# A change to a kernel

A Trainium2 kernel in Tile. Each change is traced through the code before it is run; then its result is given, and at the end why.

## The inputs

From the reference program:

~~~python
kernel_name = 'mk_perceiver_d1_seqx_r4_2cb2ee'
~~~

The reference program's inputs, by name, type and shape:

~~~text
x: float32 [16, 64, 1024]
ctx_4096: float32 [16, 1024, 1024]
L0_xattn_Wq: float32 [1024, 1024]
L0_xattn_Wk: float32 [1024, 256]
L0_xattn_Wv: float32 [1024, 256]
L0_xattn_Wo: float32 [1024, 1024]
L0_attn_wq: float32 [1024, 1024]
L0_attn_bq: float32 [1024]
L0_attn_wk: float32 [1024, 256]
L0_attn_bk: float32 [256]
L0_attn_wv: float32 [1024, 256]
L0_attn_bv: float32 [256]
L0_ffn_w_gate: float32 [2752, 1024]
L0_ffn_w_up: float32 [2752, 1024]
L0_ffn_w_down: float32 [1024, 2752]
L0_ffn_s_gate: float32 [1]
L0_ffn_s_up: float32 [1]
L0_ffn_s_down: float32 [1]
~~~

## The kernel

This version passes the check below. Parts that the changes do not touch are left out, as marked.

~~~python
import math
from contextlib import ExitStack
import numpy as np
import concourse.bass as bass
import concourse.tile as tile
from concourse import bass_isa, mybir
from concourse.masks import make_identity
from concourse._compat import with_exitstack
F32 = mybir.dt.float32
BF = mybir.dt.bfloat16
F8 = mybir.dt.float8e4
AF = mybir.ActivationFunctionType
ALU = mybir.AluOpType
AX = mybir.AxisListType
PSUM = bass.MemoryType.PSUM
DRAM = bass.MemoryType.DRAM
P = 128
DIM = 1024
B = 16
NQ = 64
NK = 1024
NT = B * NQ // P
KC = DIM // P
HD = 32
KVD = 256
INTER = 2752
NCH = 8
CW = INTER // NCH
NIC = (INTER + P - 1) // P
LAST = INTER - (NIC - 1) * P
NW = INTER * DIM
EPS = 1e-5
SCALE = HD ** -0.5
SQRT7 = math.sqrt(7.0)
MAGIC = 12582912.0
ARENA = 201.125
# ... lines 37 to 58 left out
):
    nc = tc.nc
    const = ctx.enter_context(tc.tile_pool(name="const", bufs=1))
    small = ctx.enter_context(tc.tile_pool(name="small", bufs=6))
    arenap = ctx.enter_context(tc.tile_pool(name="arena", bufs=1))
    ps_t = ctx.enter_context(tc.tile_pool(name="ps_t", bufs=1, space=PSUM))
    ps_m = ctx.enter_context(tc.tile_pool(name="ps_m", bufs=1, space=PSUM))
    ps_w_closed = ExitStack()
    ps_w = ps_w_closed.enter_context(tc.tile_pool(name="ps_w", bufs=1, space=PSUM))
    turns = {"t": 0, "m": 0, "four": 0}
    def t_tile(shape, dtype, name, n=None):
        turns["t"] ^= 1
        n = turns["t"] if n is None else n
        return ps_t.tile(shape, dtype, tag=f"t{n}", name=name)
    def m_tile(name):
        turns["m"] ^= 1
        return ps_m.tile([P, 512], F32, tag=f"m{turns['m']}", name=name)
    def four_tile(name):
        turns["four"] = (turns["four"] + 1) % 4
        if turns["four"] < 2:
            return ps_m.tile([P, 512], F32, tag=f"m{turns['four']}", name=name)
        return t_tile([P, 512], F32, name, turns["four"] - 2)
    def bank(n, name):
        if n == 2:
            return t_tile([P, 512], F32, name, 1)
        return ps_m.tile([P, 512], F32, tag=f"m{n}", name=name)
    arena = arenap.tile([P, int(ARENA * 256)], F32, name="arena")
    def place(kb, shape, dtype=F32):
        first, n = round(kb * 256), math.prod(shape) * mybir.dt.size(dtype)
        a = arena[:, first : first + (n + 3) // 4]
        if dtype != F32:
            a = a.bitcast(dtype)
        a = a[:, : math.prod(shape)]
        if len(shape) > 1:
            names = [f"a{i}" for i in range(len(shape))]
            sizes = dict(zip(names[1:], shape[1:]))
            a = a.rearrange(f"p ({' '.join(names)}) -> p {' '.join(names)}", **sizes)
        return a
    class Ring:
        def __init__(self, *kbs):
            self.kbs, self.n = kbs, 0
        def next(self, shape, dtype=F32):
            kb = self.kbs[self.n % len(self.kbs)]
            self.n += 1
            return place(kb, shape, dtype)
    ident = const.tile([P, P], F32, name="ident")
    make_identity(nc, ident)
    ident_b = const.tile([P, P], BF, name="ident_b")
    neg_half = const.tile([P, 1], F32, name="neg_half")
    nc.gpsimd.memset(neg_half, -0.5)
    ones = const.tile([P, HD], F32, name="ones")
    nc.vector.memset(ones, 1.0)
    pick = const.tile([P, 2, HD], F32, name="pick")
# ... lines 112 to 114 left out
    minus = const.tile([P, P], BF, name="minus")
    nc.vector.memset(minus, -1.0)
    bq_sb = const.tile([P, 8], F32, name="bq_sb")
    bk_sb = const.tile([P, 2], F32, name="bk_sb")
    asum = const.tile([P, 3, 2 * NCH], F32, name="asum")
    tot = const.tile([P, 3], F32, name="tot")
    wmean = const.tile([P, 3], F32, name="wmean")
    inverse = const.tile([P, 3], F32, name="inverse")
    magic = const.tile([P, 2], F32, name="magic")
    for i, c in enumerate((MAGIC, -MAGIC)):
        nc.vector.memset(magic[:, i : i + 1], c)
    wscale = const.tile([P, 3], F32, name="wscale")
    beta = const.tile([P, NT], F32, name="beta")
    cgate = const.tile([P, NT], F32, name="cgate")
    cup = const.tile([P, NT], F32, name="cup")
    dram = ctx.enter_context(tc.tile_pool(name="dram", bufs=1, space=DRAM))
    ternary = [
        [dram.tile([P, INTER], F8, name=f"ternary{m}_{c}") for c in range(NCH)] for m in range(2)
    ]
    ternary_d = dram.tile([NCH, P, INTER], F8, name="ternary2")
    ternary.append([ternary_d[c] for c in range(NCH)])
    spilled = [dram.tile([P, DIM], F32, name=f"spilled{t}") for t in range(NT)]
    results = [dram.tile([P, DIM], F32, name=f"results{t}") for t in range(NT - 2)]
    tops2 = [dram.tile([2, 2048], F32, name=f"tops2_{i}") for i in range(2)]
    tops = [dram.tile([1, 1024], F32, name=f"tops{i}") for i in range(2)]
    def layernorm(dst, src, name):
        made = []
        return [
            lambda: made.append(layernorm_scale(src, name)),
            lambda: nc.vector.tensor_scalar(
                dst, src, made[0][0][:, 0:1], made[0][1], ALU.subtract, ALU.mult
            ),
        ]
    def layernorm_scale(src, name):
        stats = small.tile([P, 2, 6], F32, tag="stats", name=f"st_{name}")
        for i in range(2):
            nc.vector.bn_stats(stats[:, i, :], src[:, bass.ts(i, 512)])
        mv = small.tile([P, 2], F32, tag="mv", name=f"mv_{name}")
        nc.vector.bn_aggr(mv, stats.rearrange("p a b -> p (a b)"))
        ve = small.tile([P, 1], F32, tag="ve", name=f"ve_{name}")
        nc.vector.tensor_scalar_add(ve, mv[:, 1:2], EPS)
        rstd = small.tile([P, 1], F32, tag="rstd", name=f"rs_{name}")
        nc.gpsimd.tensor_tensor(rstd, ve, neg_half, ALU.pow)
        return mv, rstd
    early = [place(16 * half, [4, 2, 2, 4, NQ]) for half in range(2)]
    two_tiles = [place(4 * i, [2, 2, 4 * NQ]) for i in range(2)]
    two_outputs = [place(4 * i, [2, 4, 2, NQ]) for i in range(2)]
    outputs = [place(8 + 4 * t if t < 6 else 4 * (t - 6), [2, 4, P]) for t in range(NT)]
    qa = [place(16 * g, [B * 4 * NQ]) for g in range(2)]
    queries = [a.rearrange("p (b r q) -> p b r q", r=4, q=NQ) for a in qa]
# ... lines 165 to 180 left out
    def load_x(dst, t):
        nc.sync.dma_start(dst, x[bass.ts(t, P), :])
    def load(src):
        st = stream.next([KC, 512])
        nc.sync.dma_start(st, src)
        return st
    def load_queries(st, src, engine, pieces):
        n = 4 // pieces
        for i in range(pieces):
            engine.dma_start(st[:, i * n : (i + 1) * n], src[:, i * n : (i + 1) * n])
        return st
    def matmul_steps(out, lhsT, rhs, done, pieces=2):
        made = []
        def piece(i):
            if i == 0:
                made.append(out())
            for k in range(i * KC // pieces, (i + 1) * KC // pieces):
                nc.tensor.matmul(
                    made[0], lhsT=lhsT(k), rhs=rhs(k), start=(k == 0), stop=(k == KC - 1)
                )
            if i == pieces - 1:
                done(made[0])
        return [lambda i=i: piece(i) for i in range(pieces)]
    wkvs = place(96, [KC, 512])
    first = stream.next([KC, 512])
    for k in range(KC):
        nc.sync.dma_start(first[:, k, :], ctxT[0, 0, :, k, :])
        nc.scalar.dma_start(wkvs[:, k, :], wkv[:, k, :])
    nc.scalar.copy(ident_b, ident)
    for t in range(NT // 2):
        load_x(x1[t], t)
    wqs = [load_queries(place(144, [4, KC, P]), wq[0], nc.sync, 2)]
    second = load(ctxT[0, 1])
    wqs.append(load_queries(place(160, [4, KC, P]), wq[1], nc.sync, 1))
    for t in range(NT // 2, NT):
        load_x(x1[t], t)
    for i, s in enumerate((sg, su, sd)):
        nc.sync.dma_start(wscale[:, i : i + 1], s.to_broadcast([P, 1]))
    nc.sync.dma_start(bq_sb, bq)
    nc.sync.dma_start(bk_sb, bk)
    def transposed(dst, xn, name, tile, engines):
        for i in range(2):
            tp = tile(f"{name}_{i}")
            tp = tp.rearrange("p (k q) -> p k q", k=4)
            for k in range(4):
                nc.tensor.transpose(tp[:, k, :], xn[:, bass.ts(i * 4 + k, P)], ident)
            if engines[i] == "act":
                nc.scalar.copy(dst[i], tp)
            else:
                nc.vector.tensor_copy(dst[i], tp)
    def tt_tile(name):
        return t_tile([P, 512], F32, name)
    n1T = [[place(kb + 8 * i, [4, 512]) for i in range(2)] for kb in (48, 64)]
    n1s = x1
    def transpose1(t):
        cols = bass.ts(t % 4, P)
        dst = [a[:, :, cols] for a in n1T[t // 4]]
        transposed(dst, n1s[t], f"n1p_{t}", tt_tile, ("act", "act"))
    def query(half, g, r, xT):
        dst = early[half][:, :, g, :, r, :]
        return matmul_steps(
            lambda: m_tile(f"q_{half}_{g}_{r}"),
            lambda k: wqs[g][:, r, k, :],
            lambda k: xT[k // 4][:, k % 4, :],
            lambda ps: nc.scalar.mul(
                dst, ps.rearrange("p (t b q) -> p t b q", b=2, q=NQ), SCALE
            ),
        )
    ctx_halves = {(0, 0): first, (0, 1): second}
    def load_context(b, h):
        ctx_halves[b, h] = load(ctxT[b, h])
    def project(b):
# ... lines 253 to 255 left out
        def keys(h, g):
            return matmul_steps(
                lambda: m_tile(f"k_{b}_{h}_{g}"),
                lambda k: wkvs[:, k, bass.ts(g, P)],
                lambda k: ctx_halves[b, h][:, k, :],
                lambda ps: nc.scalar.copy(kT[:, g, bass.ts(h, 512)], ps),
            )
        def values(h, kt):
            ps = m_tile(f"v_{b}_{h}_{kt}")
            for k in range(KC):
                nc.tensor.matmul(
                    ps[:, :KVD],
                    lhsT=ctx_halves[b, h][:, k, bass.ts(kt, P)],
                    rhs=wkvs[:, k, KVD:],
                    start=(k == 0),
                    stop=(k == KC - 1),
                )
            nc.scalar.copy(v[:, h * 4 + kt, :], ps[:, :KVD])
# ... lines 274 to 277 left out
    def weight_sums():
        b11, b21 = (wkvs[:, 4 * i : 4 * i + 4, 0:P] for i in range(2))
        b12, b22 = (wkvs[:, 4 * i : 4 * i + 4, P : 2 * P] for i in range(2))
        s, t, z7, z4 = (w_sums[:, i] for i in range(4))
        nc.vector.tensor_tensor(s, b11, b12, ALU.subtract)
        nc.vector.tensor_tensor(z7, b12, b22, ALU.subtract)
        nc.vector.tensor_tensor(t, b22, s, ALU.add)
        nc.vector.tensor_tensor(z4, b21, t, ALU.subtract)
    def quarter(b, h, i):
        return ctxT[b, h, :, 4 * i : 4 * i + 4, :]
    def begin_chain(b):
        nc.sync.dma_start(chained, quarter(b, 1, 0))
    def begin_pair(b):
        nc.sync.dma_start(paired, quarter(b, 1, 0))
    def add_to_chain(b, h, i):
        nc.gpsimd.dma_start(chained, quarter(b, h, i), accum_op=ALU.add)
    def add_to_pair(b):
        nc.gpsimd.dma_start(paired, quarter(b, 0, 0), accum_op=ALU.add)
    later = []
    def project_fast(b):
# ... lines 298 to 300 left out
        held = {}
# ... lines 302 to 309 left out
            def piece(i):
                if i == 0 and first:
                    held[n] = bank(n, f"{name}_{b}")
                for k in (2 * i, 2 * i + 1):
                    nc.tensor.matmul(
                        held[n],
                        lhsT=weights[:, k, :],
                        rhs=what()[:, k, :],
                        start=(first and k == 0),
                        stop=(k == 3),
                        skip_group_check=not first,
                    )
                if i == 1:
                    done(held[n])
            return [lambda: piece(0), lambda: piece(1)]
        def values(h, kts, n):
            def piece(i):
                if i == 0:
                    held[n] = bank(n, f"v_{b}_{h}_{kts[0]}")
                at, half = divmod(i, 2)
                for k in range(4 * half, 4 * half + 4):
                    nc.tensor.matmul(
                        held[n][:, bass.ts(at, KVD)],
                        lhsT=ctx_halves[b, h][:, k, bass.ts(kts[at], P)],
                        rhs=wkvs[:, k, KVD:],
                        start=(k == 0),
                        stop=(k == KC - 1),
                    )
                if i == 2 * len(kts) - 1:
                    nc.scalar.copy(
                        v[:, h * 4 + kts[0] : h * 4 + kts[-1] + 1, :],
                        held[n].rearrange("p (k c) -> p k c", c=KVD)[:, : len(kts)],
                    )
            return [lambda i=i: piece(i) for i in range(2 * len(kts))]
        def copy(out):
            return lambda ps: nc.scalar.copy(out, ps)
        def after_z7(ps):
            nc.vector.tensor_tensor(k21, ps, k12, ALU.subtract)
            nc.gpsimd.tensor_tensor(k22, k21, k22, ALU.subtract)
        z5 = product("z5", z_bank, s, lambda: chained, copy(k22))
        p1 = product("p1", x_bank, b11, lambda: whole(0, 0), copy(k12))
# ... lines 351 to 369 left out
    def project_first(kT, v):
        keys = [m_tile(f"k_first_{g}") for g in range(2)]
        vs = [ps_w.tile([P, 2, 2, 256], F32, tag=f"w{h}", name=f"v_first_{h}") for h in range(2)]
        for k in range(KC):
            for g in range(2):
                nc.tensor.matmul(
# ... lines 376 to 378 left out
                    start=(k == 0),
                    stop=(k == KC - 1),
                )
            for kt in range(4):
                nc.tensor.matmul(
# ... lines 384 to 386 left out
                    start=(k == 0),
                    stop=(k == KC - 1),
                )
        for g in range(2):
# ... lines 391 to 394 left out
    HALF = INTER // 2
    pieces_of_w = [(m, c) for m in range(3) for c in range(2 * NCH)]
    loaded = []
    def half_of(a, c):
        return a[:, (c % 2) * HALF : (c % 2 + 1) * HALF]
    def weight_source(m, c):
        whole = wd_flat[c // 2] if m == 2 else (wg, wu)[m][c // 2].rearrange("p k o -> p (k o)")
        return half_of(whole, c)
    def load_piece(i):
        if i < 2 * len(pieces_of_w):
            m, c = pieces_of_w[i % len(pieces_of_w)]
            st = ws_ring.next([HALF])
            nc.sync.dma_start(st, weight_source(m, c))
            loaded.append((i, m, c, st))
    def treat_piece():
# ... lines 410 to 412 left out
        if i < len(pieces_of_w):
            nc.scalar.activation(st, st, AF.Abs, accum_out=asum[:, m, c : c + 1])
        else:
            nc.scalar.activation(
                st, st, AF.Identity, scale=inverse[:, m : m + 1], bias=magic[:, 0:1]
# ... lines 418 to 423 left out
    def thresholds():
        nc.vector.tensor_reduce(tot, asum, AX.X, ALU.add)
        nc.gpsimd.partition_all_reduce(wmean, tot, P, bass_isa.ReduceOp.add)
    def thresholds_end():
        nc.vector.tensor_scalar_mul(wmean, wmean, 1.0 / NW)
        nc.vector.tensor_scalar_add(inverse, wmean, EPS)
        nc.vector.reciprocal(inverse, inverse)
        nc.vector.tensor_tensor(wscale, wscale, wmean, ALU.mult)
        for i in range(2):
            load_piece(len(pieces_of_w) + i)
    def in_parts(to, m):
        rest = small.tile([P, 32], F32, tag="rest")
        rest = rest[:, : math.prod(m.shape[1:])].rearrange("p (a b) -> p a b", b=m.shape[2])
        nc.vector.tensor_copy(to[:, :, :, 0], m)
        nc.vector.tensor_tensor(rest, m, to[:, :, :, 0], ALU.subtract)
        nc.vector.tensor_copy(to[:, :, :, 1], rest)
        nc.vector.tensor_tensor(to[:, :, :, 2], rest, to[:, :, :, 1], ALU.subtract)
    class Unit:
        def __init__(self, n, kT, v):
            self.n, self.b, self.g, self.kT, self.v = n, n // 2, n % 2, kT, v
            self.pts = []
        def by_key(self, i):
            ws = [
                ps_w.tile([P, 2, 2, 256], F32, tag=f"w{h}", name=f"t_{self.n}_{i}_{h}")
                for h in range(2)
            ]
            for a in range(2):
                for jj in range(4):
                    rows = bass.ts(jj, HD)
                    nc.tensor.matmul(
                        ws[jj // 2][:, jj % 2, a, :],
                        lhsT=self.kT[rows, self.g, bass.ts(i * 2 + a, P)],
                        rhs=two_tiles[self.b // 2 % 2][rows, self.g, self.b % 2, :],
                        start=True,
                        stop=True,
                    )
            pt = p_ring.next([4, 2, 256])
            self.pts.append(pt)
            for turn in range(2):
                mine, other = turn, 1 - turn
                nc.scalar.copy(pt[:, 2 * mine : 2 * mine + 2], ws[mine])
                m = most[:, bass.ts(other, 512)].rearrange("p (j c) -> p j c", j=2)
                w = ws[other]
                if i == 0:
                    nc.vector.tensor_reduce(m, w.rearrange("p j a c -> p j c a"), AX.X, ALU.max)
                else:
                    for a in range(2):
                        nc.vector.tensor_tensor(m, w[:, :, a], m, ALU.max)
        def reduce(self):
            nc.vector.transpose(blocks, most)
            top = small.tile([P, HD], F32, tag="top", name=f"top_{self.n}")
            nc.vector.tensor_reduce(
                top, blocks.rearrange("p (b k) -> p b k", k=HD), AX.X, ALU.max
            )
            for i in range(4):
                nc.vector.transpose(quarters[0:HD, i, :], top[bass.ts(i, HD), :])
            nc.vector.tensor_reduce(
                turned_top[0:HD], quarters[0:HD].rearrange("p i q -> p q i"), AX.X, ALU.max
            )
        def spread(self):
            row = tops[self.n % 2]
            nc.sync.dma_start(row.rearrange("o (n c) -> (o n) c", n=HD), turned_top[0:HD])
            nc.sync.dma_start(shift_by, tops[self.n % 2].to_broadcast([P, 1024]))
        def exponentials(self, i):
            pt = self.pts[i]
            by = shift_by.rearrange("p (j c) -> p j c", j=4)[:, :, None, :]
            nc.vector.tensor_tensor(pt, pt, by.to_broadcast([P, 4, 2, 256]), ALU.subtract)
            nc.scalar.activation(pt, pt, AF.Exp)
        def sums(self, i):
            pt = self.pts[i]
            if i == 0:
                nc.gpsimd.tensor_tensor(acc, pt[:, :, 0], pt[:, :, 1], ALU.add)
            else:
                for a in range(2):
                    nc.gpsimd.tensor_tensor(acc, acc, pt[:, :, a], ALU.add)
        def values(self, waves):
            if waves[0] == 0:
                self.po = t_tile([P, 512], F32, f"o_{self.n}", 0)
            for i in waves:
                for a in range(2):
                    kt = i * 2 + a
                    for jj in range(4):
                        nc.tensor.matmul(
                            self.po[bass.ts(jj, HD), 0:256],
                            lhsT=self.v[:, kt, bass.ts(self.g * 4 + jj, HD)],
                            rhs=self.pts[i][:, jj, a, :],
                            start=(kt == 0),
                            stop=(kt == 7),
                        )
        def finish(self):
            for jj in range(4):
                nc.tensor.matmul(
                    self.po[bass.ts(jj, HD), 256:512],
                    lhsT=ones,
                    rhs=acc[:, jj, :],
                    start=True,
                    stop=True,
                )
        def quotients(self):
            nc.vector.reciprocal(rs, self.po[:, 256:512])
            view = two_outputs[self.b // 2 % 2][:, self.g]
            split = lambda a: a.rearrange("p (r q) -> p r q", q=NQ)
            if self.b % 2 == 0:
                nc.vector.tensor_tensor(aside[self.g], self.po[:, 0:256], rs, ALU.mult)
            else:
                nc.vector.tensor_tensor(
                    view[:, :, 1, :], split(self.po[:, 0:256]), split(rs), ALU.mult
                )
                nc.gpsimd.tensor_copy(view[:, :, 0, :], split(aside[self.g]))
    wos = []
    def project_out(t, h):
        cols = bass.ts(h, 512)
        return matmul_steps(
            lambda: m_tile(f"wo_{t}_{h}"),
            lambda k: outputs[t][:, k // 4, k % 4, :],
            lambda k: wos[h][:, k, :],
            lambda ps: nc.vector.tensor_tensor(xs[t][:, cols], ps, xs[t][:, cols], ALU.add),
            pieces=4,
        )
# ... lines 543 to 556 left out
    bv_sb = place(192.75, [KVD])
    wkvs2 = place(32, [KC, 512])
    wqs2 = []
    swap = [(i + HD // 2) % HD for i in range(HD)]
    def norm2(t):
        n2s[t] = n2_ring.next([DIM])
        for step in layernorm(n2s[t], xs[t], f"n2_{t}"):
            step()
    def transpose2(t, tile):
        half, tl = t // 4, t % 4
        cols = bass.ts(tl, P)
        transposed([a[:, :, cols] for a in n2T[half]], n2s[t], f"n2p_{t}", tile, ("act", "dve"))
    def rotary(dst, ps, bias):
        split = lambda a: a.rearrange("p (b q) -> p b q", q=NQ)
        cos, sin = (
            rope_sb[:, None, i * NQ : (i + 1) * NQ].to_broadcast([P, 8, NQ]) for i in range(2)
        )
        biased, turned = biased_ring.next([512]), turned_ring.next([512])
        nc.scalar.activation(biased, ps, AF.Identity, bias=bias)
        nc.vector.stream_shuffle(turned, biased, swap)
        nc.vector.tensor_tensor(split(turned), split(turned), sin, ALU.mult)
        nc.gpsimd.tensor_tensor(split(biased), split(biased), cos, ALU.mult)
        nc.gpsimd.tensor_tensor(dst, split(biased), split(turned), ALU.add)
    def project2(half, tile):
        bs = slice(half * 8, half * 8 + 8)
        def chunk(name, dst, w, col, bias):
            return matmul_steps(
                lambda: tile(f"{name}_{half}"),
                lambda k: w(k, col),
                lambda k: n2T[half][k // 4][:, k % 4, :],
                lambda ps: rotary(dst, ps, bias),
            )
        def values(tl):
            ps = tile(f"v2_{half}_{tl}")
            for k in range(KC):
                nc.tensor.matmul(
                    ps[:, :KVD],
                    lhsT=n2T[half][k // 4][:, k % 4, bass.ts(tl, P)],
                    rhs=wkvs2[:, k, KVD:],
                    start=(k == 0),
                    stop=(k == KC - 1),
                )
            nc.vector.tensor_tensor(v2[:, half * 4 + tl, :], ps[:, :KVD], bv_sb, ALU.add)
# ... lines 600 to 613 left out
                )
        return steps
    class Tile2:
        def __init__(self, t, w):
            self.t, self.w = t, w
        def by_key(self):
            t = self.t
            s = self.w.rearrange("p j (g c) -> p j g c", g=2)
            for g in range(2):
                for b2 in range(2):
                    for jj in range(4):
                        rows = bass.ts(jj, HD)
                        b = 2 * t + b2
                        nc.tensor.matmul(
                            s[bass.ts(b2, NQ), jj, g, :],
                            lhsT=kT2[rows, g, b, :],
                            rhs=qa[g][rows, bass.ts(b, 256)],
                            start=True,
                            stop=True,
                        )
            self.p = p2_ring.next([4, 2, 256])
            self.flat = self.p.rearrange("p j g c -> p (j g c)")
            for i in range(2):
                nc.scalar.copy(
                    self.flat[:, bass.ts(i, 1024)],
                    self.w[:, 2 * i : 2 * i + 2].rearrange("p j c -> p (j c)"),
                )
            self.top = small.tile([P, 2 * HD], F32, tag="top2", name=f"top2_{t}")
        def maxima(self, i):
            cols = bass.ts(i, 1024)
            nc.vector.transpose(blocks2[:, cols], self.flat[:, cols])
            nc.vector.tensor_reduce(
                self.top[:, bass.ts(i, HD)],
                blocks2[:, cols].rearrange("p (b k) -> p b k", k=HD),
                AX.X,
                ALU.max,
            )
        def row(self):
            for q in range(4):
                for i in range(2):
                    nc.vector.transpose(
                        quarters2[0:HD, q // 2 * 2 + i, q % 2, :],
                        self.top[bass.ts(q, HD), bass.ts(i, HD)],
                    )
            nc.vector.tensor_reduce(
                turned2[0:HD], quarters2[0:HD].rearrange("p n q c -> p n c q"), AX.X, ALU.max
            )
            rows = tops2[self.t % 2]
            nc.sync.dma_start(
                rows.rearrange("b (i p c) -> p (b i) c", i=2, c=HD), turned2[0:HD]
            )
            for b2 in range(2):
                nc.sync.dma_start(
                    shift2[bass.ts(b2, NQ)], rows[b2 : b2 + 1].to_broadcast([NQ, 2048])
                )
        def subtract(self):
            nc.vector.tensor_tensor(self.flat, self.flat, shift2, ALU.subtract)
        def exponentials(self):
            nc.scalar.activation(self.flat, self.flat, AF.Exp, scale=SCALE)
        def values(self):
            t, p, w = self.t, self.p, self.w
            for g in range(2):
                for jj in range(4):
                    for b2 in range(2):
                        rows = bass.ts(b2, NQ)
                        nc.tensor.matmul(
                            w[bass.ts(jj, HD), b2, bass.ts(g, 256)],
                            lhsT=v2[rows, t, bass.ts(g * 4 + jj, HD)],
                            rhs=p[rows, jj, g, :],
                            start=True,
                            stop=True,
                        )
            for g in range(2):
                for jj in range(4):
                    for b2 in range(2):
                        rows = bass.ts(b2, NQ)
                        nc.tensor.matmul(
                            w[bass.ts(jj, HD), 2 + b2, 0:256],
                            lhsT=pick[rows, g, :],
                            rhs=p[rows, jj, g, :],
                            start=(g == 0),
                            stop=(g == 1),
                        )
            for b2 in range(2):
                nc.scalar.copy(
                    oS[:, :, :, b2, :], w[:, b2].rearrange("p (g r q) -> p g r q", g=2, q=NQ)
                )
            nc.scalar.copy(
                sS.rearrange("p r b q -> p b r q"),
                w[:, 2:4, 0:256].rearrange("p b (r q) -> p b r q", q=NQ),
            )
        def finish(self):
            t, w = self.t, self.w
            flat = lambda a: a.rearrange("p b q -> p (b q)")
            for r in range(4):
                nc.tensor.transpose(w[:, 2, bass.ts(r, P)], flat(sS[:, r]), ident)
            for g in range(2):
                for r in range(4):
                    nc.tensor.transpose(w[:, g, bass.ts(r, P)], flat(oS[:, g, r]), ident)
            rt = small.tile([P, 4, 4, 2], F32, tag="rt", name=f"rt_{t}")
            nc.vector.reciprocal(
                rt, w[:, 2].rearrange("p (r j c) -> p r j c", r=4, j=4)[:, :, :, 0:2]
            )
            done = oS.rearrange("p g r b q -> p g (r b q)")
            for g in range(2):
                nc.vector.tensor_tensor(
                    done[:, g].rearrange("p (j r d) -> p r j d", j=4, r=4),
                    w[:, g].rearrange("p (r j d) -> p r j d", r=4, j=4),
                    rt[:, :, :, g : g + 1].to_broadcast([P, 4, 4, HD]),
                    ALU.mult,
                )
            nc.gpsimd.tensor_tensor(xs[t], xs[t], done.rearrange("p g c -> p (g c)"), ALU.add)
    xn3_at, xq_at = 180, 166
    xqT = [
        place(kb, [KC, P], BF)
        for kb in (176, 178, 193.75, 195.75, 168.5, 170.5, 93.9375, 28)
    ]
    inter = [
        place(kb, [INTER]) for kb in (48, 58.75, 69.5, 80.25, 0, 10.75, 136, 146.75)
    ]
    wb_ring = Ring(32, 34.6875, 37.375, 40.0625, 91.25, 42.75)
    relu_ring = Ring(45.4375, 192.25, 199.625)
    prod_ring = Ring(172.5, 174)
    wds = [place(112 + c if c < 16 else 6 + c, [DIM], F8) for c in range(NIC)]
    q_ring = Ring(157.5, 162.875)
    qT_ring = Ring(48, 59)
    xq3 = {}
    wbs = {}
    def quantize(t):
        xn = place(xn3_at, [DIM])
        statistics, normalize = layernorm(xn, xs[t], f"n3_{t}")
        b = beta[:, t : t + 1]
        rb = small.tile([P, 1], F32, tag="rb", name=f"rb_{t}")
        def magnitude():
            normalize()
            nc.vector.tensor_reduce(b, xn, AX.X, ALU.add, apply_absolute_value=True)
        def scaled():
            nc.vector.tensor_scalar_mul(b, b, 1.0 / DIM)
            nc.vector.tensor_scalar_add(rb, b, EPS)
            nc.vector.reciprocal(rb, rb)
            nc.vector.tensor_scalar(xn, xn, SQRT7, rb, ALU.mult, ALU.mult)
        def rounded():
            nc.vector.tensor_scalar(xn, xn, -8.0, 7.0, ALU.max, ALU.min)
            xq3[t] = place(xq_at, [DIM], BF)
            nc.vector.tensor_scalar(xq3[t], xn, MAGIC, MAGIC, ALU.add, ALU.subtract)
            nc.gpsimd.tensor_tensor(cgate[:, t : t + 1], b, wscale[:, 0:1], ALU.mult)
            nc.gpsimd.tensor_tensor(cup[:, t : t + 1], b, wscale[:, 1:2], ALU.mult)
        return [statistics, magnitude, scaled, rounded]
    def transpose3(t):
        tp = t_tile([P, KC, P], BF, f"xqp_{t}")
        for k in range(KC):
            nc.tensor.transpose(tp[:, k, :], xq3[t][:, bass.ts(k, P)], ident_b)
        nc.scalar.copy(xqT[t], tp)
    def fetch(n):
        wbs[n] = []
        for i in range(2):
            q = wb_ring.next([KC, CW], F8)
            queue = nc.sync if n < 3 else nc.gpsimd
            queue.dma_start(q.rearrange("p k o -> p (k o)"), ternary[i][n % NCH])
            wbs[n].append(q)
    def gate_up(n, t, banks, scalar=False):
        c = n % NCH
        relu, prod = relu_ring.next([CW]), prod_ring.next([CW])
        for i in range(2):
            ps = banks(i)
            for k in range(KC):
                nc.tensor.matmul(
                    ps[:, :CW],
                    lhsT=xqT[t][:, k, :],
                    rhs=wbs[n][i][:, k, :],
                    start=(k == 0),
                    stop=(k == KC - 1),
                )
            if i == 0:
                nc.scalar.activation(relu, ps[:, :CW], AF.Relu, scale=cgate[:, t : t + 1])
        if scalar:
            nc.scalar.activation(prod, ps[:, :CW], AF.Copy, scale=cup[:, t : t + 1])
            nc.scalar.activation(relu, relu, AF.Square)
            nc.gpsimd.tensor_tensor(inter[t][:, bass.ts(c, CW)], prod, relu, ALU.mult)
            return
        nc.vector.scalar_tensor_tensor(
            prod, ps[:, :CW], cup[:, t : t + 1], relu, ALU.mult, ALU.mult
        )
        nc.gpsimd.tensor_tensor(inter[t][:, bass.ts(c, CW)], prod, relu, ALU.mult)
    cos_down, q8, qTs = {}, {}, {}
    def quantize8(t):
        gamma = small.tile([P, 1], F32, tag="gamma", name=f"gamma_{t}")
        rg = small.tile([P, 1], F32, tag="rg", name=f"rg_{t}")
        def magnitude():
            nc.vector.tensor_reduce(gamma, inter[t], AX.X, ALU.max, apply_absolute_value=True)
            nc.vector.tensor_scalar_add(rg, gamma, EPS)
            nc.vector.reciprocal(rg, rg)
        def scale():
            nc.vector.tensor_scalar(inter[t], inter[t], 127.0, rg, ALU.mult, ALU.mult)
        def rounded():
            q8[t] = q_ring.next([INTER], BF)
            nc.vector.tensor_scalar(q8[t], inter[t], MAGIC, MAGIC, ALU.add, ALU.subtract)
            co = small.tile([P, 1], F32, tag="co", name=f"co_{t}")
            nc.vector.tensor_scalar(co, gamma, 1.0 / 127.0, wscale[:, 2:3], ALU.mult, ALU.mult)
            cos_down[t] = co
        return [magnitude, scale, rounded]
    def fetch_down():
        wd_rows = ternary_d.rearrange("c p f -> (c p f)").rearrange("(i h) -> i h", h=DIM)
        nc.gpsimd.memset(wds[NIC - 1][LAST:], 0.0)
        for c0, c1 in ((0, 16), (16, NIC - 1)):
            nc.sync.dma_start(
                place(112 if c0 == 0 else 22, [c1 - c0, DIM], F8),
                wd_rows[c0 * P : c1 * P].rearrange("(c p) h -> p c h", p=P),
            )
        nc.sync.dma_start(wds[NIC - 1][:LAST], wd_rows[(NIC - 1) * P :])
    def transpose8(t):
        def piece(c0):
            if c0 == 0:
                qTs[t] = qT_ring.next([NIC, P], BF)
                nc.gpsimd.memset(qTs[t][LAST:, NIC - 1, :], 0.0)
            q, qT = q8[t], qTs[t]
            n = min(8, NIC - c0)
            tp = t_tile([P, 8, P], BF, f"qp_{t}_{c0}")
            full = n if c0 + n < NIC else n - 1
            for c in range(full):
                nc.tensor.transpose(tp[:, c, :], q[:, bass.ts(c0 + c, P)], ident_b)
            if full < n:
                nc.tensor.transpose(tp[:LAST, full, :], q[:, (NIC - 1) * P :], ident_b)
            nc.scalar.copy(qT[:, c0 : c0 + full, :], tp[:, :full, :])
            if full < n:
                nc.scalar.copy(qT[:LAST, NIC - 1, :], tp[:LAST, full, :])
        return [lambda c0=c0: piece(c0) for c0 in range(0, NIC, 8)]
    def down(t, h, inside=None):
        cols = bass.ts(h, 512)
        ps = m_tile(f"d_{t}_{h}")
        for c in range(NIC):
            nc.tensor.matmul(
                ps,
                lhsT=qTs[t][:, c, :],
                rhs=wds[c][:, cols],
                start=(c == 0),
                stop=(c == NIC - 1),
            )
            if inside and c == NIC // 2:
                inside()
        nc.vector.scalar_tensor_tensor(
            xs[t][:, cols], ps, cos_down[t], xs[t][:, cols], ALU.mult, ALU.add
        )
        nc.sync.dma_start(out[bass.ts(t, P), cols], xs[t][:, cols])
    fillers = []
    def fill(n=1):
        for _ in range(n):
            if fillers:
                fillers.pop(0)()
    with tc.manual_schedule():
        kT, v, key_steps, value_steps = project(0)
        project_first(kT, v)
        norms = [layernorm(n1s[t], x1[t], f"n1_{t}") for t in range(NT)]
        for t in range(NT + 1):
            if t < NT:
                norms[t][0]()
            if t:
                norms[t - 1][1]()
        for i in range(2):
            load_piece(i)
        for t in range(NT // 2):
            key_steps[1][t]()
            transpose1(t)
        unit, last = Unit(0, kT, v), None
        for half in range(2):
            for g in range(2):
                for r in range(4):
                    for step in query(half, g, r, n1T[half]):
                        step()
                    if half == 0 and g == 1:
                        transpose1(4 + r)
                    if half == 1 and r % 2 == 0:
                        unit.by_key(2 * g + r // 2)
                    treat_piece()
                    if half == 1 and g == 1 and r == 2:
                        unit.reduce()
            for t in (2, 3) if half == 0 else ():
                nc.sync.dma_start(spilled[t], place(4 * t, [DIM]))
        unit.spread()
        load_context(1, 0)
        for t in range(4, NT):
            nc.sync.dma_start(spilled[t], place(4 * t, [DIM]))
        fillers += value_steps[1]
        tiles = [(kT, v)]
        for n in range(2 * B):
            b = n // 2
            if n % 2 == 0:
                fill(len(fillers))
                if b == 0:
                    load_context(1, 1)
                    kT, v, key_steps, value_steps = project(1)
                    for h in range(2):
                        for step in key_steps[h] + value_steps[h]:
                            fillers += [step, lambda: None]
                elif b + 1 < B:
                    kT, v, steps = project_fast(b + 1)
                    fillers += steps
                if b + 1 < B:
                    tiles.append((kT, v))
                else:
                    for t in range(4):
                        load_x(xs[t], t)
# ... lines 916 to 918 left out
                    for t in (0, 1):
                        for h in range(2):
                            fillers += project_out(t, h)
            following = Unit(n + 1, *tiles[(n + 1) // 2]) if n + 1 < 2 * B else None
            for i in range(4):
                if following:
                    following.by_key(i)
                    if i == 3:
                        following.reduce()
                if following and i == 3:
                    following.spread()
                if n == 8 and i < 2:
                    (thresholds, thresholds_end)[i]()
                if i == 2 and n == 2 * B - 3:
                    wos.append(load(wo[0]))
                if i == 1 and n == 2 * B - 2:
                    nc.sync.dma_start(wkvs2, wkv2)
                fast, odd = 1 <= b < B - 1, n % 2
                if not odd and fast:
                    if i == 2:
                        load_context(b + 1, 1)
                if odd and b + 2 < B:
                    if i == 1:
                        begin_chain(b + 2)
                    if i == 2:
                        load_context(b + 2, 0)
                        begin_pair(b + 2)
                if n == 1 and i == 1:
                    weight_sums()
                t = n // 4 - 1
                if n % 4 == 0 and 0 <= t < NT - 2:
                    if i == 2:
                        nc.sync.dma_start(results[t], place(4 * (t % 2), [DIM]))
                    if i == 3:
                        nc.sync.dma_start(place(4 * (t % 2), [DIM]), spilled[t + 2])
                if n == 2 * B - 3 and i == 2:
                    for t in (4, 5, 0, 1, 2, 3):
                        nc.sync.dma_start(outputs[t].rearrange("p g r c -> p (g r c)"), results[t])
                fill(2)
                if i == 0 and not odd and fast:
                    add_to_chain(b + 1, 0, 0)
                if i < 3 and (n < 8 or i % 2 == 0 and (n, i) != (8, 0) or odd and i == 1):
                    treat_piece()
                held_back = not odd and fast
                if i in (1, 2) and following:
                    unit.exponentials(2 * i - 2)
                    if i == 1 or not held_back:
                        unit.sums(2 * i - 2)
                if i == 1 and not odd and fast:
                    add_to_pair(b + 1)
                if i == 1 and not following:
                    unit.exponentials(1)
                    unit.sums(1)
                fill(1 if i == 0 and fast else 2)
                if n < 8 and i == 0:
                    treat_piece()
                if i == 2 and held_back:
                    add_to_chain(b + 1, 0, 1)
                    unit.sums(1)
                    unit.sums(2)
                if i == 1 and odd and b + 2 < B:
                    add_to_chain(b + 2, 1, 1)
                if last and i == 0:
                    last.values((2, 3))
                    last.finish()
                if i == 0 and not following:
                    unit.exponentials(0)
                    unit.sums(0)
                if i in (1, 2) and following:
                    unit.exponentials(2 * i - 1)
                    if i == 2 or not held_back:
                        unit.sums(2 * i - 1)
                while later:
                    later.pop(0)()
                if last and i == 1:
                    last.quotients()
                if i == 1 and not following:
                    for e in (2, 3):
                        unit.exponentials(e)
                        unit.sums(e)
                if i == 2:
                    unit.values((0, 1))
                if i == 3 and not following:
                    unit.values((2, 3))
            if n == 2 * B - 4:
                for t in (4, 5):
                    load_x(xs[t], t)
            if n == 2 * B - 3:
                wos.append(load(wo[1]))
            if n == 2 * B - 2:
                for t in (6, 7):
                    load_x(xs[t], t)
            last, unit = unit, following
        fill(len(fillers))
        for t in (2, 3):
            for h in range(2):
                fillers += project_out(t, h)
                if t == 2:
                    fillers += [lambda h=h: norm2(h)]
            fillers += [lambda t=t: (transpose2(t - 2, m_tile), norm2(t))]
        fill(9)
        last.finish()
        last.quotients()
        fill(len(fillers))
        for h in range(2):
            fillers += project_out(6, h)
        fillers += [lambda: transpose2(2, m_tile)]
        for h in range(2):
            fillers += project_out(7, h)
        fill(len(fillers))
        transpose2(3, m_tile)
        nc.sync.dma_start(rope_sb, rope)
        nc.sync.dma_start(bv_sb, bv.to_broadcast([P, KVD]))
        for g in range(2):
            wqs2.append(load_queries(stream.next([4, KC, P]), wq2[g], nc.sync, 1))
        for n, step in enumerate(project2(0, m_tile)):
            step()
            if n % 2 == 1 and n < 8:
                norm2(4 + n // 2)
            if n % 2 == 1 and 2 < n < 10:
                transpose2(4 + n // 2 - 1, tt_tile)
        fillers += project2(1, four_tile)
        ps_w_closed.close()
        ps_w2 = ps_w_closed.enter_context(tc.tile_pool(name="ps_w2", bufs=1, space=PSUM))
        w = ps_w2.tile([P, 4, 512], F32, name="w2")
        fill(2)
        two, last = None, None
        for t in range(NT + 1):
            two, last = (Tile2(t, w) if t < NT else None), two
            late = t >= NT // 2
            if t == NT // 2 - 2:
                for n in range(2):
                    fetch(n)
            if t == NT // 2:
                fill(len(fillers))
                fetch(2)
                steps = [(n, tt) for n in range(NCH) for tt in range(NT // 2)]
                steps[:12] = [
                    (n, tt) for tiles in ((0, 1), (2,), (3,)) for n in range(3) for tt in tiles
                ]
                def beside(n, tt):
                    gate_up(n, tt, lambda i: four_tile(f"gu_{n}_{tt}_{i}"), scalar=True)
                    if tt == NT // 2 - 1:
                        fetch(n + 3)
                fillers += [lambda s=s: beside(*s) for s in steps]
            if t == NT // 2:
                fill(2)
            pieces = quantize(t - 1) if last and two else []
            def piece():
                if pieces:
                    pieces.pop(0)()
            if two:
                two.by_key()
                two.maxima(0)
                two.maxima(1)
                two.row()
            fill()
            if t == NT // 2 + 1:
                transpose3(t - 2)
            if last:
                last.exponentials()
            fill()
            if last:
                last.values()
            fill()
            if last:
                last.finish()
            fill()
            if t > 1 and t != NT // 2 + 1:
                transpose3(t - 2)
            for n in range(3):
                if n == 2 and two:
                    two.subtract()
                if n == 2 and two and t <= NT // 2:
                    break
                fill()
                piece()
            while pieces:
                piece()
        fill(len(fillers))
        pieces = quantize(NT - 1)
        steps = [(n, t) for n in range(NCH, 2 * NCH) for t in range(NT // 2, NT)]
        steps[:12] = [s for s in steps[:12] if s[1] < NT - 1] + [s for s in steps[:12] if s[1] == NT - 1]
        beside = {9 + 2 * i: step for i, step in enumerate(sum(map(quantize8, range(4)), []))}
        beside[0] = fetch_down
        for i, piece in enumerate(pieces):
            beside[(1, 2, 4, 5)[i]] = piece
        beside[7] = lambda: transpose3(NT - 1)
        for t in range(2):
            for i, step in enumerate(transpose8(t)):
                beside[14 + 8 * t + 2 * i] = step
            beside[20 + 8 * t] = lambda t=t: (down(t, 0), down(t, 1))
        more = None
        for i, (n, t) in enumerate(steps):
            if i == 2:
                ps_w_closed.close()
                more = ctx.enter_context(tc.tile_pool(name="ps_g", bufs=4, space=PSUM))
            if more:
                gate_up(n, t, lambda j: more.tile([P, 512], F32, tag="g", name=f"g_{n}_{t}_{j}"))
            else:
                gate_up(n, t, lambda j: four_tile(f"gu_{n}_{t}_{j}"))
            if i in beside:
                beside[i]()
            if t == NT - 1 and n + 3 < 2 * NCH:
                fetch(n + 3)
        for step in transpose8(2):
            step()
        for t in range(2, NT):
            if t + 2 < NT:
                for step in quantize8(t + 2):
                    step()
            down(t, 0)
            following = transpose8(t + 1) if t + 1 < NT else []
            for step in following[:2]:
                step()
            down(t, 1, following[2] if following else None)
def _rope_constants():
    inv = np.float32(1.0) / np.float32(10000.0) ** (
        np.arange(0, HD, 2, dtype=np.float32) / np.float32(HD)
    )
    ang = np.arange(NQ, dtype=np.float32)[:, None] * inv.astype(np.float32)[None, :]
    rows = np.arange(P) % (HD // 2)
    sign = np.where(np.arange(P) % HD < HD // 2, -1.0, 1.0).astype(np.float32)
    cos, sin = np.cos(ang).astype(np.float32), np.sin(ang).astype(np.float32)
    return np.concatenate([cos.T[rows], sin.T[rows] * sign[:, None]], axis=1)
def _query_weights(w):
    return w.reshape(KC, P, 2, 4, 4, HD).transpose(2, 1, 4, 0, 3, 5).reshape(2, P, 4, KC, P)
def _kv_weights(wk, wv):
    return np.concatenate([wk, wv], axis=1).reshape(KC, P, 512).transpose(1, 0, 2)
def _up_weights(w):
    return w.reshape(NCH, CW, KC, P).transpose(0, 3, 2, 1)
def kernel(**inputs):
    import concourse.bacc as bacc
    from concourse.bass_utils import run_bass_kernel_spmd
    a = {k: np.asarray(v) for k, v in inputs.items()}
    arrays = {
        "x": a["x"].reshape(B * NQ, DIM),
        "ctxT": a["ctx_4096"].reshape(B, 2, 512, KC, P).transpose(0, 1, 4, 3, 2),
        "wq": _query_weights(a["L0_xattn_Wq"]),
        "wkv": _kv_weights(a["L0_xattn_Wk"], a["L0_xattn_Wv"]),
        "wo": a["L0_xattn_Wo"]
        .reshape(2, 4, 4, HD, 2, 512)
        .transpose(4, 1, 3, 0, 2, 5)
        .reshape(2, P, 8, 512),
        "wq2": _query_weights(a["L0_attn_wq"]),
        "wkv2": _kv_weights(a["L0_attn_wk"], a["L0_attn_wv"]),
        "bq": a["L0_attn_bq"].reshape(2, 4, 4, HD).transpose(1, 3, 0, 2).reshape(P, 8),
        "bk": a["L0_attn_bk"].reshape(2, P).T,
        "bv": a["L0_attn_bv"].reshape(1, KVD),
        "wg": _up_weights(a["L0_ffn_w_gate"]),
        "wu": _up_weights(a["L0_ffn_w_up"]),
        "wd": a["L0_ffn_w_down"].T,
        "sg": a["L0_ffn_s_gate"].reshape(1, 1),
        "su": a["L0_ffn_s_up"].reshape(1, 1),
        "sd": a["L0_ffn_s_down"].reshape(1, 1),
        "rope": _rope_constants(),
    }
    arrays = {f"in_{k}": np.ascontiguousarray(v) for k, v in arrays.items()}
    nc = bacc.Bacc("TRN2", target_bir_lowering=False, num_devices=1)
    args = [
        nc.dram_tensor(k, v.shape, mybir.dt.from_np(v.dtype), kind="ExternalInput").ap()
        for k, v in arrays.items()
    ]
    args.append(nc.dram_tensor("out_0", (B * NQ, DIM), F32, kind="ExternalOutput").ap())
    with tile.TileContext(nc) as tc:
        kernel_body(tc, *args)
    r = run_bass_kernel_spmd(nc, [arrays], core_ids=[0])
    return r.results[0]["out_0"].reshape(B, NQ, DIM)
~~~

## The check

Each version is built for the chip and then run in the instruction-level simulator with its race detector on. The run must end, and the outputs must be finite and agree with the reference within bounds. A version can fail by a data race, a semaphore race, a deadlock, NaN or inf, wrong values, a read of memory that it has not written, or a refusal by the build. The simulator fills memory that was never written with NaN and refuses most reads of bytes that still belong to an earlier tile. Tile gives a tile its slot at its first write; tiles of one tag take their slots in the order in which the code first writes them, while other ready work may be reordered; a deadlock over slots is found when the kernel is built. The race detector takes semaphore waits and drains, with what follows from them, as order. Queue order serves between TensorE's matmuls and transposes, except in the row-tile case below; on another engine it does not order a compute instruction's write after an earlier compute instruction's read, whatever the distance. It also counts as data races, when nothing orders them, two engines on one PSUM bank and 32-partition quadrant, reads included; two matmuls from different row tiles of one tiling mode into one bank and quadrant; and two Pool instructions in which different Q7 cores both read or both write the same 16 partitions, the cores being counted from each operand's start partition. A wait on an engine's compute instruction covers its earlier compute instructions. Most reads of SBUF or PSUM bytes last written under another tensor's name are refused, padding included.

## Change 1, to the kernel above

~~~diff
--- before.py
+++ after.py
@@ -756,14 +756,14 @@
             nc.vector.tensor_scalar(xn, xn, -8.0, 7.0, ALU.max, ALU.min)
             xq3[t] = place(xq_at, [DIM], BF)
             nc.vector.tensor_scalar(xq3[t], xn, MAGIC, MAGIC, ALU.add, ALU.subtract)
-            nc.gpsimd.tensor_tensor(cgate[:, t : t + 1], b, wscale[:, 0:1], ALU.mult)
-            nc.gpsimd.tensor_tensor(cup[:, t : t + 1], b, wscale[:, 1:2], ALU.mult)
         return [statistics, magnitude, scaled, rounded]
     def transpose3(t):
-        tp = t_tile([P, KC, P], BF, f"xqp_{t}")
+        tp = t_tile([P, KC, P], BF, f"xqp_{t}", 0 if turns["four"] == 3 else 1)
         for k in range(KC):
             nc.tensor.transpose(tp[:, k, :], xq3[t][:, bass.ts(k, P)], ident_b)
         nc.scalar.copy(xqT[t], tp)
+        nc.gpsimd.tensor_tensor(cgate[:, t : t + 1], beta[:, t : t + 1], wscale[:, 0:1], ALU.mult)
+        nc.gpsimd.tensor_tensor(cup[:, t : t + 1], beta[:, t : t + 1], wscale[:, 1:2], ALU.mult)
     def fetch(n):
         wbs[n] = []
         for i in range(2):
@@ -1061,23 +1061,24 @@
                     if tt == NT // 2 - 1:
                         fetch(n + 3)
                 fillers += [lambda s=s: beside(*s) for s in steps]
-            if t == NT // 2:
-                fill(2)
             pieces = quantize(t - 1) if last and two else []
             def piece():
                 if pieces:
                     pieces.pop(0)()
+            if t == NT // 2:
+                last.exponentials()
+                fill(2)
             if two:
                 two.by_key()
                 two.maxima(0)
                 two.maxima(1)
                 two.row()
             fill()
+            if last and t != NT // 2:
+                last.exponentials()
+                fill()
             if t == NT // 2 + 1:
                 transpose3(t - 2)
-            if last:
-                last.exponentials()
-            fill()
             if last:
                 last.values()
             fill()
~~~

### Trace

1. Hunks in order:
 - `rounded()` loses the two Pool writes of `cgate` and `cup`.
 - `transpose3` names its PSUM tag (`t0` if `turns["four"] == 3`, else `t1`) and ends with the two Pool writes, reading `beta[:, t]`.
 - At t=4, `last.exponentials()` moves ahead of `fill(2)` and `two.by_key()`.
 - The other `exponentials` plus `fill()` run only if `last and t != NT // 2`, before the t=5 `transpose3(3)`. One filler pop is lost at t=0 and one at t=4.

2. Are `cgate`/`cup` operands legal and written in time? They are [P,1] F32 SBUF columns, legal on Pool. `beta` is written by `magnitude`, scaled by 1/DIM in `scaled`, and not changed afterwards. `gate_up` reads `xqT[t]` as well, written in the same `transpose3`, so only trace order counts. All operands of these two Pool writes start at partition 0, so no core crosses into another's partitions. Vector to Pool and Pool to ScalarE edges are tracked by Tile.

3. Does a gate step for tile 2 or 3 come before its transpose? The list is six steps for tiles 0 and 1, three for tile 2, then three for tile 3. At t=4 the new pops are 2, then 1, then one after `values` and one after `finish`: five, all tiles 0/1. `transpose3(2)` follows, then two pops: (2,1) and (0,2). At t=5, two pops take (1,2) and (2,2), then comes `transpose3(3)`; the next pop is (0,3). The order holds with no step to spare.

4. Tail: `transpose3(4)`, `(5)`, `(6)` run at t=6, 7, 8. `transpose3(7)` sits at i=7; its pieces ran at 1, 2, 4, 5, and the first tile-7 gate is i=9. Columns 4 to 7 are written before their reads.

5. Is `xq3` at 166 overwritten before its transpose at t=5? Quantize pieces run only in the `for n in range(3)` loop, after `transpose3(3)`. That loop closes it.

6. Exponentials at t=4: tile 3's `subtract` was traced in iteration 3, so the ACT in-place Exp reads subtracted values. It is applied once, since the later branch excludes t=4. `last.values()` still follows. `two.row()` changes `shift2` only after that subtract. `w` keeps its order of users.

7. The lost pop at t=0 shifts the `project2(1, four_tile)` fillers. Visible parts imply ten two-piece chunks (two keys, eight queries) and four value steps: 24 fillers, 14 tiles. Their exact order is in left-out lines. Pops: 2 first, then t=0 gives 5 and t=1 gives 6, so 13 at the t=2 start; four more make 17 at `transpose3(0)`. An odd count can leave a chunk open. Does the transpose then wait on a slot whose later matmuls stand behind it in the TensorE queue?

8. Taking keys, values, queries in sequence, pop 17 opens tile 11, and 11 mod 4 = 3: the open bank is `t1`. The new line selects 0. At t=3, 17+2+4 = 23 pops: tile 14 is open, 14 mod 4 = 2, bank `t0`, and the line selects 1. More generally, the rule avoids the newest `four_tile`; with `four` at 0 or 1 the open tile is in an `m` tag. With chunks opened one at a time, no slot cycle arises. The [P,8,P] BF tile takes 2048 bytes, one bank, as before. Separate banks also keep the open accumulation bits safe.

9. Does the delay let a writer overtake a pending reader? `fetch(0)` and `fetch(1)` at t=2 overwrite 32 to 42.75 KiB, inside `wkvs2`, now after 13 pops instead of 14. Key and value steps must be done; in the order of step 8 they are the first eight. The hidden lines end with a deeply indented close, consistent with queries last but not proof. `xqT[1]` at 178 KiB is now written with one query piece pending; that piece uses `wqs2`, `n2T[1]` and rotary rings whose addresses are left out. Nothing printed shows overlap. The last filler is popped later in t=3, before the t=4 `by_key`.

10. Later bank use: from t=4 `fill(len(fillers))` has emptied the project steps, and each `gate_up` consumes both its tiles within one call. `transpose3` holds no tile across calls either, so its choice of tag cannot block. `transpose3(7)` sees a frozen `turns["four"]`, harmless because `more` serves the gates. `t_tile` still toggles `turns["t"]`, so `transpose8` alternates as before.

11. Forecast: no printed line yields a fault. The riskiest access is the transpose into a `t` bank beside an open chunk, closed by `0 if turns["four"] == 3 else 1`. The remaining doubt is hidden arena placement and filler order.

Verdict before the run: it passes the check (chance of passing: 86 in 100).

### Result

The version passed the check. It also gave the right result on a Trainium2 chip.

## Why change 1 passed

A near version deadlocked:

~~~text
DeadlockException: Deadlock detected!
Tile xqp_0_7743 (needed by I-7744, InstMatmult from kernel.py::763) is waiting for a slot of tag 't1' of pool 'ps_t' (bufs=1); all of that tag's slots are held by q2_4_1_7738.
If the tiles on a line above must be live at the same time, raise bufs= for their tag or give some of them another tag.
  line 1184, in kernel: with tile.TileContext(nc) as tc:
~~~

From that version to this one:

~~~diff
--- before.py
+++ after.py
@@ -759,5 +759,5 @@
         return [statistics, magnitude, scaled, rounded]
     def transpose3(t):
-        tp = t_tile([P, KC, P], BF, f"xqp_{t}")
+        tp = t_tile([P, KC, P], BF, f"xqp_{t}", 0 if turns["four"] == 3 else 1)
         for k in range(KC):
             nc.tensor.transpose(tp[:, k, :], xq3[t][:, bass.ts(k, P)], ident_b)
~~~

The change could most easily have broken at `transpose3(0)`. Removing one `fill()` at t=0 makes the count before it 2 + 5 + 6 + 4 = 17 fillers, where the earlier kernel had 18. With eight pops for keys and values (that order is left out), pop 17 is the first piece of the fifth query chunk. It opens the eleventh `four_tile`; 11 mod 4 is 3, so the bank is `t1`.

The near version used the plain toggle and asked for `t1` too. Its message matches: `xqp_0_7743` waits for `t1`, "held by q2_4_1_7738". The second piece, which finishes and releases that tile, is traced after the transpose. With `bufs=1` neither can proceed.

`0 if turns["four"] == 3 else 1` picks `t0` there, whose last chunk is complete. At `transpose3(1)`, after 23 pops, the fourteenth tile is open in `t0` and the line picks `t1`. From t=4 all project steps have been popped. The deciding rule, a slot is not reused while its tile still has pending users, comes from the message. The earlier kernel was protected by its even count: no two-piece chunk was open. The version also passed on the chip.

The trace in hindsight. Steps 7 and 8 decided it, and the message bears out their count: `q2_4_1` is the fifth query, the eleventh tile, in `t1`. Step 5 is false in "Quantize pieces run only in the `for n in range(3)` loop": `while pieces:` runs the rest after it, and the last tile's pieces run through `beside`. The pieces that could overwrite `xq3[3]`, those of `quantize(4)` and later, all come after `transpose3(3)`, so its conclusion stands. Steps 7 to 9 rested on filler order in the left-out part of `project2`; the holder's name agrees with queries last. The pass settles the doubt in step 9 about `wkvs2` and hidden arena addresses for this version. The other counts, including 13, 17, 23 and the five pops at t=4, recount correctly.

To carry over. When a change removes a filler call between pieces that keep a PSUM tile open, recount the pops up to each interleaved tile request and check that its tag is not the one held by the open chunk.
